# A change to a kernel

A Trainium2 kernel in raw Bass for eight cores. Each change is traced through the code before it is run; then its result is given, and at the end why.

## The inputs

The reference program's inputs, by name, type and shape, before any split over the cores:

~~~text
L0_attn_x: float32 [8, 256, 128]
L0_attn_W_q: float32 [128, 128]
L0_attn_W_k: float32 [128, 128]
L0_attn_W_v: float32 [128, 128]
L0_ffn_Wr1: float32 [128, 64]
L0_ffn_br1: float32 [64]
L0_ffn_ln_scale: float32 [64]
L0_ffn_ln_bias: float32 [64]
L0_ffn_Wr2: float32 [64, 8]
L0_ffn_br2: float32 [8]
L0_ffn_W1: float32 [8, 128, 1024]
L0_ffn_b1: float32 [8, 1024]
L0_ffn_W2: float32 [8, 512, 128]
L0_ffn_b2: float32 [8, 128]
L1_attn_conv1_w: float32 [512, 1, 5]
L1_attn_conv1_b: float32 [512]
L1_attn_conv2_w: float32 [128, 4, 5]
L1_attn_conv2_b: float32 [128]
L1_attn_ln0_g: float32 [128]
L1_attn_ln0_b: float32 [128]
L1_attn_Wq: float32 [4, 128, 128]
L1_attn_bq: float32 [4, 128]
L1_attn_Wk: float32 [4, 128, 128]
L1_attn_bk: float32 [4, 128]
L1_attn_Wv: float32 [4, 128, 128]
L1_attn_bv: float32 [4, 128]
L1_attn_lnA_g: float32 [4, 128]
L1_attn_lnA_b: float32 [4, 128]
L1_attn_W1: float32 [128, 512]
L1_attn_b1: float32 [512]
L1_attn_W2: float32 [512, 128]
L1_attn_b2: float32 [128]
L1_attn_ln2_g: float32 [128]
L1_attn_ln2_b: float32 [128]
L1_ffn_w1_w: float32 [512, 128]
L1_ffn_w1_s: float32 [512]
L1_ffn_w2_w: float32 [512, 128]
L1_ffn_w2_s: float32 [512]
L1_ffn_h1_w: float32 [512, 512]
L1_ffn_h1_s: float32 [512]
L1_ffn_h2_w: float32 [512, 512]
L1_ffn_h2_s: float32 [512]
L1_ffn_w3_w: float32 [128, 512]
L1_ffn_w3_s: float32 [128]
~~~

## The kernel

This version passes the check below. Parts that the changes do not touch are left out, as marked.

~~~python
from contextlib import ExitStack
import numpy as np
import concourse.bass as bass
from concourse import mybir
F32 = mybir.dt.float32
F32R = mybir.dt.float32r
ALU = mybir.AluOpType
ACT = mybir.ActivationFunctionType
AX = mybir.AxisListType
P = 128
CORES, N, D = 8, 256, 128
T = N // P
E, F = 8, 512
FC = F // P
R = D // 2
L = 4
HEADS = 16
HD = D // HEADS
TAPS, PAD = 5, 2
J = 4
STEPS = E * FC
W1SETS = 3
SLOTS = 5
YB = 3
ADDED = (0, 3, 2, 1, 4, 5, 6, 7)
READY = (3, 4, 2, 3, 4, 5, 6, 7)
FREED = {5: 2, 6: 3, 7: 4}
BIAS_AT = 4
# ... lines 29 to 37 stand in the diff
    def __init__(self, *parts):
        self.at, self.n = {}, 0
        for name, width in parts:
            self.at[name] = slice(self.n, self.n + width)
            self.n += width
    def __getitem__(self, name):
        return self.at[name]
FIRST = Cols(("xF", N), ("wkv", 2 * D))
SECOND = Cols(("wq", D), ("x_t", T * D), ("ident", P))
ROUTER = Cols(("wr1", R), ("br1", R), ("r_g", 1), ("r_b", 1), ("wr2", E), ("br2", E), ("number", E),
              ("e_b1", 2 * FC * E), ("e_b2", D))
EXPERT = Cols(("w1", 2 * F), ("w2", FC * D))
TERN = Cols(("w12", 2 * F), ("h1", FC * F), ("h2", FC * F), ("w3", FC * D))
TERN_CUTS = TERN["w3"].start // TERN_CUT
TERN_READY = {n: TERN[n].stop // TERN_CUT for n in ("w12", "h1", "h2")}
LATE = Cols(("c1_w", J * TAPS), ("c2_w", J * TAPS), ("c1_b", J), ("c2_b", 1), ("f_b1", FC), ("w1_s", FC), ("w2_s", FC),
            ("h1_s", FC), ("h2_s", FC), ("gain", L + 1), ("shift", L + 1), ("bq", L), ("swap", P), ("head", HEADS),
            ("head21", HEADS), ("headmask", D), ("cos_t", T * D), ("sin_t", T * D), ("cosF", N), ("sinF", N),
            ("ln2_g", D), ("ln2_b", D), ("w3_s", D))
ATT = Cols(*[(f"{i}{w}", n) for i in range(L) for w, n in (("kv", 2 * D), ("q", D), ("qsw", D))], ("f_w1", F), ("f_w2", F))
ROWS = Cols(("kv", L * 2 * D), ("f_b2", D))
class Steps:
    def __init__(self, sem, *steps):
        self.sem, self.first, self.count, self.n = sem, {}, dict(steps), 0
        for name, count in steps:
            assert name not in self.first
            self.first[name] = self.n
            self.n += count
    def after(self, name, k=0):
        return self.first[name] + k + 1
# ... lines 68 to 71 left out
def staggered(names):
    return sorted(((n, t) for n in names for t in range(T)), key=lambda x: names.index(x[0]) + 1.5 * x[1])
def norm_steps(before=(), ends=("apply",), order=abreast):
    return [(f"{n}{t}", 1) for n, t in order((*before, "stats", "aggr"))] + [(f"{n}{t}", 1) for t in range(T) for n in ends]
def handed_pe(i):
    return [*([("sumT", T), ("kv", T)] if i < L else []), ("hT", T)]
def handed_act(i):
    return [("sumF", T), ("nF0", 1), ("k0", 1), ("nF1", 1), ("k1", 1)] if i < L else [("lastF", T)]
def build(nc, a, out):
    ctx = ExitStack()
    with ctx:
        def sb(name, shape, dt=F32):
            return ctx.enter_context(nc.sbuf_tensor(name, shape, dt))
        def sem(name):
            return ctx.enter_context(nc.semaphore(name))
        bank = [ctx.enter_context(nc.psum_tensor(f"bank{i}", [P, 512], F32)) for i in range(8)]
# ... lines 88 to 92 left out
        late = sb("late", [P, LATE.n])
        att_w = sb("att_w", [P, ATT.n])
        rows = sb("rows", [1, ROWS.n])
        ident = second[:, SECOND["ident"]]
        x_t = second[:, SECOND["x_t"]].rearrange("p (t d) -> p t d", t=T)
        def col(name, k=0):
            at = LATE[name].start + k
            return late[:, at:at + 1]
# ... lines 101 to 108 left out
        warm = sb("warm", [P, 4])
# ... lines 110 to 128 left out
        which = sb("which", [P, T, E], mybir.dt.uint32)
# ... lines 130 to 132 left out
        both = sb("both", [P, T, E])
# ... lines 134 to 143 left out
        x2_t = sb("x2_t", [P, T, D])
        x2b_t = sb("x2b_t", [P, T, D])
        x2F = sb("x2F", [P, N + 2 * PAD])
        diag1 = sb("diag1", [P, len(C1_PE) * TAPS, P])
        diag2 = sb("diag2", [P, len(PE2), P])
        c1F = sb("c1F", [P, J, N + 2 * PAD])
        c2F = sb("c2F", [P, 2, N])
        c2P = sb("c2P", [P, N])
        tap = p[:].rearrange("p a c n -> p (a c) n")
        tap2 = [tap[:, TAPS + n if TAPS + n < 2 * FC else n, :] for n in range(len(POOL2) * 2)]
        def in_slots(slot, *shape):
            at, size = slot * EXPERT.n, int(np.prod(shape))
            v = expert[:].rearrange("p s n -> p (s n)")[:, at:at + size]
            return v.rearrange("p (a b) -> p a b", a=shape[0])
        gain_w, shift_w = (in_slots(SLOTS - 2, 2 * L, 2 * D)[:, n * L:(n + 1) * L, :] for n in range(2))
        q_w = in_slots(SLOTS - 2, 3 * L, 2 * D)[:, 2 * L:, :]
        kv_w = in_slots(0, L, 4 * D)
# ... lines 161 to 164 left out
        q_bias = sb("q_bias", [P, 2 * L])
# ... lines 166 to 190 left out
        set_pool = Steps(sem("set_pool"), *[(name, 1) for name in ("mean_of", "half", "eps0", "eps1", "eps2", "eps3", "eps4", "eps5", "ones", "pads", "x2pad", "warm",
                                                                   "offset", "centred")])
        q_scaled, q_biased = sem("q_scaled"), sem("q_biased")
        kv_scaled, kv_biased, kv_made, kv_kept = sem("kv_scaled"), sem("kv_biased"), sem("kv_made"), sem("kv_kept")
        mix_pe = Steps(sem("mix_pe"), ("k", T), ("q", T), ("v", T), ("mean", 1), ("T", T))
        mix_act = Steps(sem("mix_act"), ("k2", T), ("k", T), ("q2", T), ("x1hi", T), ("x1F", T))
        mix_vec = Steps(sem("mix_vec"), ("clipk", 1), ("clipq", 1), ("kv", T), ("q", T),
                        *norm_steps(before=("gated", "sum")), ("x1lo", T))
        mix_pool = Steps(sem("mix_pool"), ("rk", 1), ("rq", 1), ("rstd", 1))
        w1_hi, w1_lo, first_lo = sem("w1_hi"), sem("w1_lo"), sem("first_lo")
        route_pe = Steps(sem("route_pe"), ("h", 1), ("hT", 1), ("logit", 1), ("wT", 1), ("b2", 1))
        route_act = Steps(sem("route_act"), ("gelu", 1), ("lead", 1), ("wT", 1))
        route_vec = Steps(sem("route_vec"), ("stats", T), ("aggr", T), ("norm", T), ("best", T), ("which", T),
                          ("less", 1), ("whichf", 1), ("first", T), ("apart", T), ("both", T), ("twice", T), ("weight", 1),
                          ("acc", 1))
# ... lines 206 to 221 stand in the diff
                        ("h_t1", 1), *handed_pe(i + 1)) for i in range(L)]
        att_act = [Steps(sem(f"att_act{i}"), ("q0", 1), ("qsw0", 1), ("q1", 1), ("qp1", 1), ("qsw1", 1), ("hF0", 1), ("hF1", 1),
                         *handed_act(i + 1)) for i in range(L)]
        att_vec = [Steps(sem(f"att_vec{i}"), ("k0", 3), ("k1", 3), ("kmh", 1), ("q0", 2), ("qc1", 1), ("kvm", 1), ("qs1", 1),
                         ("den", 1), ("z", 1), *norm_steps(before=("oz", "sum"), order=staggered,
                                                           ends=("apply", "kv") if i + 1 < L else ("apply",))) for i in range(L)]
        att_pool = [Steps(sem(f"att_pool{i}"), ("kr0", 1), ("qp0", 1), ("rstd", T)) for i in range(L)]
        ffn_pe = Steps(sem("ffn_pe"), ("up", T * FC), ("down", T), ("T", T))
        ffn_act = Steps(sem("ffn_act"), ("gelu", T * FC))
        ffn_order = [(n[:-1], int(n[-1])) for n in (
            "istats0 iaggr0 igain0 istats1 iaggr1 iapply0 ostats0 igain1 oaggr0 "
            "iapply1 ostats1 oaggr1 oapply0 oapply1").split()]
        ffn_vec = Steps(sem("ffn_vec"), *[(f"{n}{t}", 1) for n, t in ffn_order])
        ffn_pool = Steps(sem("ffn_pool"), ("irstd", T), ("orstd", T))
        ter_pe = Steps(sem("ter_pe"), ("gu", FC), ("h1", FC), ("h2", FC), ("y", T))
        behind = [(n, c) for c in range(FC + 1) for n, c in ((0, c), (1, c - 1)) if 0 <= c < FC]
        ter_act = Steps(sem("ter_act"), ("x3hi", T), *[(("silu", "hAhi")[n] + str(c), 1) for n, c in behind], ("h1", FC), ("h2", FC))
        ter_vec = Steps(sem("ter_vec"), ("x3lo", T), *[(("h", "hAlo")[n] + str(c), 1) for n, c in behind],
                        *[(f"{n}{c}", 1) for c in range(FC) for n in ("hBhi", "hBlo")], *norm_steps(order=in_turn))
        ter_pool = Steps(sem("ter_pool"), ("rstd", T))
        block = ctx.enter_context(nc.Block())
        def norm_parts(dve, steps, src, eps, ready=None, tag=""):
            def stats(t):
                if ready:
                    ready(t)
                nc.vector.bn_stats(st[eps][:, t, 0:6], src[t]).then_inc(steps.sem, 1)
            def aggr(t):
                dve.wait_ge(steps.sem, steps.after(f"{tag}stats{t}"))
                dve.wait_ge(set_pool.sem, set_pool.after("eps3"))
                nc.vector.bn_aggr(mv[:, :, t], st[eps][:, t, :]).then_inc(steps.sem, 1)
            return {tag + "stats": stats, tag + "aggr": aggr}
        def norm_apply(dve, steps, src, dst, power, t, tag=""):
            dve.wait_ge(power.sem, power.after(tag + "rstd", min(t, power.count[tag + "rstd"] - 1)))
            nc.vector.tensor_scalar(dst[:, t, :], src[t], mv[:, 0, t:t + 1], rs[:, t:t + 1], ALU.subtract, ALU.mult).then_inc(steps.sem, 1)
        def normalise(dve, steps, src, dst, eps, power, before=(), ready=None, then=None, order=abreast):
            parts = (*before, *norm_parts(dve, steps, src, eps, ready).values())
            for part, t in order(parts):
                part(t)
            for t in range(T):
                norm_apply(dve, steps, src, dst, power, t)
# ... lines 262 to 268 left out
        def turn(pe, steps, src, dst, vec, name="apply", warm=None):
            for t in range(T):
                pe.wait_ge(vec.sem, vec.after(f"{name}{t}"))
                nc.tensor.transpose(dst[t][:, tile(t)], src[:, t, :], ident).then_inc(steps.sem, 1)
                if warm is not None and t < T - 1:
                    stay_warm(warm, 1)
        def hi_products(dst, whi, wlo, xhi, start):
            nc.tensor.matmul(dst, whi, xhi, start=start, stop=False)
            nc.tensor.matmul(dst, wlo, xhi, start=False, stop=False)
        def lo_product(dst, whi, xlo, stop):
            return nc.tensor.matmul(dst, whi, xlo, start=False, stop=stop)
        def stay_warm(dst, n):
            for _ in range(n):
                nc.tensor.matmul(dst[:, 0:P], mean_of[:], mean_of[:], start=True, stop=True)
        k0_bank, v0_bank, q0_bank, mean_bank, x1_bank = bank[0:2], bank[2:4], bank[4:6], bank[6], [bank[3], bank[2]]
        gate_bank, up_bank, route_bank = bank[4:6], bank[6:8], bank[2]
        y_bank = [[(bank[0], bank[1], bank[3])[e % YB][:, (e // YB % 2) * N + t * D:(e // YB % 2) * N + (t + 1) * D] for t in range(T)]
                  for e in range(E)]
        y_bank[E - 1][T - 1] = route_bank[:, 0:D]
# ... lines 288 to 294 stand in the diff
        up1_bank, down_bank = [bank[i] for i in (0, 1, 2, 7, 4, 3)], bank[5:7]
        tgate_bank, tup_bank = [bank[i] for i in (0, 1, 5, 3)], [bank[i] for i in (2, 7, 6, 4)]
        h1_bank, h2_bank, ty_bank = [bank[i] for i in (0, 2, 1, 7)], [bank[i] for i in (5, 6, 3, 4)], [bank[0], bank[2]]
        fw1, fw2 = att_w[:, ATT["f_w1"]], att_w[:, ATT["f_w2"]].rearrange("p (c d) -> p c d", c=FC)
        w3 = tern[:, TERN["w3"]].rearrange("p (c d) -> p c d", c=FC)
        def tern_cut(n):
            return slice(n * TERN_CUT, (n + 1) * TERN_CUT)
        def tw(v, name, k, c):
            at = TERN[name].start + k * F + c * P
            return v[:, at:at + P]
        @block.sync
        def _(sp):
            sp.dma_start(first[:], a["first"]).then_inc(first_got, 16)
            sp.dma_start(second[:], a["second"]).then_inc(second_got, 16)
# ... lines 309 to 311 left out
            for e in range(1, E):
                if e == SLOTS:
                    sp.dma_start(rows[:], a["rows"]).then_inc(rows_got, 16)
                    sp.dma_start(late[:], a["late"]).then_inc(late_got, 16)
# ... lines 316 to 325 left out
        def _(pe):
            xF, wkv, wq = first[:, FIRST["xF"]], first[:, FIRST["wkv"]], second[:, SECOND["wq"]]
            pe.wait_ge(set_pool.sem, set_pool.after("mean_of"))
# ... lines 329 to 338 left out
            for t in range(T):
                pe.wait_ge(mix_vec.sem, mix_vec.after("kv", t))
                mm = nc.tensor.matmul(mean_bank[:, 0:D], mean_of[:], kv_t[:, t, :], start=(t == 0), stop=(t == T - 1))
            mm.then_inc(mix_pe.sem, 1)
            stay_warm(up_bank[1], 12)
            turn(pe, mix_pe, x1_t, x1_bank, mix_vec, warm=up_bank[1])
            def down(s):
                e, j = divmod(s, FC)
                if j == 0 and e in FREED:
                    pe.wait_ge(moe_acc, T * (ADDED.index(FREED[e]) + 1))
# ... lines 349 to 352 left out
                pe.wait_ge(moe_p, s + 1)
                at = EXPERT["w2"].start + j * D
                apart = e == E - 1
                for t in range(T):
                    mm = nc.tensor.matmul(y_bank[e][t], p[:, e % 2, j, tile(t)], expert[:, e % SLOTS, at:at + D],
                                          start=(j == 0 and (t == 0 or apart)), stop=(j == FC - 1 and (t == T - 1 or apart)))
                    if j == FC - 1:
                        mm.then_inc(moe_y, 1)
            def route_h():
                pe.wait_ge(router_got, 16)
                pe.wait_ge(set_pool.sem, set_pool.after("ones"))
# ... lines 364 to 367 left out
                for t in range(T):
                    mm = nc.tensor.matmul(route_bank[:, t * R:(t + 1) * R], x1F[:, tile(t)], router[:, ROUTER["wr1"]],
                                          start=False, stop=(t == T - 1))
                mm.then_inc(route_pe.sem, 1)
            def route_turn():
                for t in range(T):
                    pe.wait_ge(route_vec.sem, route_vec.after("norm", t))
                    mm = nc.tensor.transpose(route_bank[0:R, N + t * P:N + (t + 1) * P], hn[:, t, :], ident)
                mm.then_inc(route_pe.sem, 1)
            def route_logits():
# ... lines 378 to 381 left out
                for t in range(T):
                    mm = nc.tensor.matmul(route_bank[:, t * E:(t + 1) * E], hT[:, tile(t)], router[0:R, ROUTER["wr2"]],
                                          start=False, stop=(t == T - 1))
                mm.then_inc(route_pe.sem, 1)
            def route_weights():
                pe.wait_ge(route_vec.sem, route_vec.after("weight"))
                for t in range(T):
                    mm = nc.tensor.transpose(route_bank[0:E, N + t * P:N + (t + 1) * P], wts[:, t, :], ident)
                mm.then_inc(route_pe.sem, 1)
            def route_bias():
                pe.wait_ge(route_act.sem, route_act.after("wT"))
                for t in range(T):
                    mm = nc.tensor.matmul(route_bank[:, tile(t)], wT[:, tile(t)], router[0:E, ROUTER["e_b2"]], start=True, stop=True)
                mm.then_inc(route_pe.sem, 1)
# ... lines 396 to 403 left out
            for s in range(STEPS):
# ... lines 405 to 416 left out
                if s >= 2:
                    pe.wait_ge(moe_p, s - 1)
# ... lines 419 to 426 left out
            for s in range(STEPS - LAG, STEPS):
                down(s)
            def kv_weights(i):
                pe.wait_ge(set_pool.sem, set_pool.after("centred"))
                pe.wait_ge(kv_scaled, 2 * i + 1)
                nc.tensor.matmul(kv_w_bank[i][:, 0:2 * D], centred[:], gain_w[:, i, :], start=True, stop=True)
            def kv_biases(i):
                pe.wait_ge(kv_biased, i + 1)
                nc.tensor.matmul(kv_w_bank[i][:, 2 * D:4 * D], ones[:], shift_w[:, i, :], start=True, stop=True).then_inc(kv_made, 1)
            def early_kv(i, m, act, vec, between=None):
                for t in range(T):
                    pe.wait_ge(vec.sem, vec.after(f"sum{t}"))
                    nc.tensor.transpose(sum_turned[t], sum_t[:, t, :], ident).then_inc(m.sem, 1)
                    if t == 0 and between:
                        between()
                pe.wait_ge(kv_kept, i + 1)
                for t in range(T):
                    pe.wait_ge(act.sem, act.after("sumF", t))
                    nc.tensor.matmul(kv_bank[t][:, 0:2 * D], sumF[:, t, :], kv_w[:, i, 0:2 * D], start=True, stop=True).then_inc(m.sem, 1)
            def q_shifted(layers):
                for i in layers:
                    nc.tensor.matmul(q_bias_bank[:, i:i + 1], att_w[:, ATT[f"{i}q"]], col("shift", i),
                                     start=True, stop=True).then_inc(q_biased, 1)
            for i in range(2):
                kv_weights(i)
                kv_biases(i)
# ... lines 453 to 459 stand in the diff
                pe.wait_ge(conv_act.sem, conv_act.after("x2F", t))
            pe.wait_ge(diags, len(C1_PE) * TAPS + len(PE2))
            pe.wait_ge(set_pool.sem, set_pool.after("x2pad"))
            for n in range(len(C1_PE)):
                for k in range(TAPS):
# ... lines 465 to 483 stand in the diff
            pe.wait_ge(att_got, 16)
            for i in range(L):
                m, act, vec, pool = att_pe[i], att_act[i], att_vec[i], att_pool[i]
                was_act = att_act[i - 1] if i else conv_act
                pe.wait_ge(q_scaled, i + 1)
                for t in range(T):
                    pe.wait_ge(was_act.sem, was_act.after(f"nF{t}"))
                    for n in range(2):
                        mm = nc.tensor.matmul(q_bank[t][:, tile(n)], q_w[:, i, tile(n)], nF[:, tile(t)], start=True, stop=True)
                    mm.then_inc(m.sem, 1)
                    pe.wait_ge(was_act.sem, was_act.after(f"k{t}"))
                    mm = nc.tensor.matmul(kmean, kg[:, t, :], mean_of[:, 0:1], start=(t == 0), stop=(t == T - 1))
                mm.then_inc(m.sem, 1)
                pe.wait_ge(pool.sem, pool.after("kr0"))
# ... lines 498 to 509 left out
                for t in range(T):
# ... lines 511 to 515 left out
                    nc.tensor.transpose(h_bank[t][:, tile(t)], hF[:, tile(t)], ident).then_inc(m.sem, 1)
                if i + 2 < L:
                    kv_weights(i + 2)
                    early_kv(i + 1, m, act, vec, lambda: kv_biases(i + 2))
                elif i + 1 < L:
# ... lines 521 to 527 left out
                turn(pe, m, xhat, turn_bank, vec, warm=q_bank[0])
            was_act = att_act[L - 1]
# ... lines 530 to 537 left out
            for t in range(T):
                nc.tensor.matmul(down_bank[t][:, 0:D], hF[:, tile(t)], ident, start=False, stop=False)
                for c in range(FC):
                    pe.wait_ge(ffn_act.sem, ffn_act.after("gelu", t * FC + c))
                    mm = nc.tensor.matmul(down_bank[t][:, 0:D], ffh[:, c, tile(t)], fw2[:, c, :], start=False, stop=(c == FC - 1))
                mm.then_inc(ffn_pe.sem, 1)
            stay_warm(up1_bank[0], 12)
            turn(pe, ffn_pe, x3_t, turn_bank, ffn_vec, "oapply", warm=up1_bank[0])
# ... lines 546 to 555 left out
            for name, dst, hi, lo, got, n in (("h1", h1_bank, hAhi, hAlo, (ter_act, "hAhi"), "hAlo"),
# ... lines 557 to 567 left out
                for c in range(FC):
                    for k in range(FC - LAST_K, FC):
# ... lines 570 to 572 left out
                        mm = lo_product(dst[c][:, 0:N], tw(thi, name, k, c), lo[:, k, :], k == FC - 1)
                    mm.then_inc(ter_pe.sem, 1)
                if name == "h1":
                    for t in range(T):
                        pe.wait_ge(ter_act.sem, ter_act.after("h1", t))
                        nc.tensor.matmul(ty_bank[t][:, 0:D], ident, x3_t[:, t, :], start=True, stop=False)
            pe.wait_ge(w3_scaled, 1)
            for t in range(T):
                for k in range(FC):
                    pe.wait_ge(ter_act.sem, ter_act.after("h2", k))
                    mm = nc.tensor.matmul(ty_bank[t][:, 0:D], h2[:, k, tile(t)], w3[:, k, :], start=False, stop=(k == FC - 1))
                mm.then_inc(ter_pe.sem, 1)
        @block.scalar
        def _(act):
            act.wait_ge(set_pool.sem, set_pool.after("warm"))
            nc.scalar.activation(warm[:, 1:2], warm[:, 0:1], ACT.Gelu_apprx_tanh)
            for n, (name, src) in enumerate((("k", k0_bank), ("q", q0_bank))):
                for t in range(T):
                    act.wait_ge(mix_pe.sem, mix_pe.after(name, t))
                    nc.scalar.activation(sq[:, n, t, :], src[t][:, 0:D], ACT.Square,
                                         accum_out=ssq[:, n, t:t + 1]).then_inc(mix_act.sem, 1)
                if name == "k":
                    for t in range(T):
                        nc.scalar.copy(k_sb[:, t, :], k0_bank[t][:, 0:D]).then_inc(mix_act.sem, 1)
            def split_w1(e, part):
# ... lines 598 to 601 left out
                nc.scalar.copy(w1hi[:, e % W1SETS, half], expert[:, e % SLOTS, EXPERT["w1"]][:, half]).then_inc(w1_hi, 1)
            split_w1(0, 0)
            split_w1(0, 1)
            for t in range(T):
                act.wait_ge(mix_pe.sem, mix_pe.after("T", t))
                nc.scalar.copy(x1hi[:, tile(t)], x1_bank[t][:, tile(t)]).then_inc(mix_act.sem, 1)
            for t in range(T):
                act.wait_ge(mix_vec.sem, mix_vec.after("x1lo", t))
                nc.scalar.copy(x1F[:, tile(t)], x1_bank[t][:, tile(t)]).then_inc(mix_act.sem, 1)
# ... lines 611 to 619 left out
            def route_wT():
                act.wait_ge(route_pe.sem, route_pe.after("wT"))
                nc.scalar.copy(wT[:], route_bank[0:E, N:2 * N]).then_inc(route_act.sem, 1)
            def split_tern(n):
                act.wait_ge(tern_got, 16)
                nc.scalar.copy(thi[:, tern_cut(n)], tern[:, tern_cut(n)]).then_inc(tern_hi, 1)
            def scaled_kv(i):
# ... lines 627 to 629 left out
                for dst, by in ((gain_w, "gain"), (shift_w, "shift")):
                    nc.scalar.mul(dst[:, i, :], att_w[:, ATT[f"{i}kv"]], col(by, i)).then_inc(kv_scaled, 1)
            def scaled_q(i):
                at = slice(ATT[f"{i}q"].start, ATT[f"{i}qsw"].stop)
                nc.scalar.mul(q_w[:, i, :], att_w[:, at], col("gain", i)).then_inc(q_scaled, 1)
            aside = {9: route_gelu, 15: route_lead, 20: route_wT, **{25 + i: lambda i=i: scaled_kv(i) for i in range(L)},
                     29: lambda: scaled_q(0)}
            for s in range(STEPS):
# ... lines 638 to 641 left out
                if s >= 2:
                    act.wait_ge(moe_p, s - 1)
                at = ROUTER["e_b1"].start + e * 2 * FC + FC + j
                nc.scalar.activation(g[:, s % 2, :], gate_bank[s % 2][:, 0:N], ACT.Gelu_apprx_tanh,
                                     bias=router[:, at:at + 1]).then_inc(moe_gelu, 1)
# ... lines 647 to 650 left out
            act.wait_ge(set_pool.sem, set_pool.after("warm"))
            nc.scalar.activation(warm[:, 1:2], warm[:, 0:1], ACT.Gelu)
            def keep_kv(i):
                act.wait_ge(kv_made, i + 1)
                nc.scalar.copy(kv_w[:, i, :], kv_w_bank[i][:]).then_inc(kv_kept, 1)
            def gained(i, t, src):
                return nc.scalar.activation(hF[:, tile(t)], src[:, tile(t)], ACT.Identity, scale=col("gain", i), bias=col("shift", i))
            def handed(i, m, pe, vec):
                if i < L:
                    for t in range(T):
                        act.wait_ge(pe.sem, pe.after("sumT", t))
                        nc.scalar.copy(sumF[:, t, :], sum_turned[t]).then_inc(m.sem, 1)
                if 1 <= i < L - 1:
                    keep_kv(i + 1)
                for t in range(T):
                    act.wait_ge(pe.sem, pe.after("hT", t))
                    if i < L:
                        nc.scalar.copy(nF[:, tile(t)], turn_bank[t][:, tile(t)]).then_inc(m.sem, 1)
                    else:
                        gained(i, t, turn_bank[t]).then_inc(m.sem, 1)
                    if i < L:
# ... lines 672 to 674 left out
            keep_kv(1)
            for t in range(T):
                act.wait_ge(conv_pe.sem, conv_pe.after("T", t))
                nc.scalar.copy(x2F[:, PAD + t * P:PAD + (t + 1) * P], turn_bank[t][:, tile(t)]).then_inc(conv_act.sem, 1)
            act.wait_ge(late_got, 16)
            act.wait_ge(set_pool.sem, set_pool.after("x2pad"))
            act.wait_ge(conv_act.sem, conv_act.after("x2F", T - 1))
            for k in range(TAPS):
                nc.scalar.mul(tap[:, k, :], x2F[:, k:k + N], col("c1_w", C1_POOL * TAPS + k)).then_inc(conv_act.sem, 1)
            inner = slice(PAD, PAD + N)
            for j in GELU_ORDER:
                if j in C1_PE:
                    act.wait_ge(conv_pe.sem, conv_pe.after("tap1", C1_PE.index(j)))
                elif j == C1_POOL:
# ... lines 689 to 695 stand in the diff
                    nc.scalar.mul(tap2[pool2.index(at)], c1F[:, at[0], at[1]:at[1] + N],
                                  col("c2_w", at[0] * TAPS + at[1])).then_inc(conv_act.sem, 1)
# ... lines 698 to 706 stand in the diff
                for t in range(T):
                    act.wait_ge(pe.sem, pe.after("q", t))
                    for n, dst in enumerate((qg, qsg)):
                        nc.scalar.activation(dst[:, tile(t)], q_bank[t][:, tile(n)], ACT.Gelu,
                                             bias=q_bias[:, n * L + i:n * L + i + 1]).then_inc(m.sem, 1)
                        if (t, n) == (1, 0):
                            act.wait_ge(m.sem, m.after("q1"))
                            nc.scalar.activation(qp[:, tile(1)], qg[:, tile(1)], ACT.Identity, bias=offset[:, 0:1]).then_inc(m.sem, 1)
                for t in range(T):
                    act.wait_ge(was_act.sem, was_act.after(f"nF{t}"))
                    gained(i, t, nF).then_inc(m.sem, 1)
                split_tern(i + 1)
                handed(i + 1, m, pe, att_vec[i])
            for n in range(T * FC):
                t, c = divmod(n, FC)
                act.wait_ge(ffn_pe.sem, ffn_pe.after("up", n))
                nc.scalar.activation(ffh[:, c, tile(t)], up1_bank[n % len(up1_bank)][:, 0:P], ACT.Gelu,
                                     bias=col("f_b1", c)).then_inc(ffn_act.sem, 1)
            nc.scalar.activation(warm[:, 2:3], warm[:, 0:1], ACT.Silu)
            for t in range(T):
                act.wait_ge(ffn_pe.sem, ffn_pe.after("T", t))
                nc.scalar.copy(x3hi[:, tile(t)], turn_bank[t][:, tile(t)]).then_inc(ter_act.sem, 1)
            for n, c in behind:
                if n == 0:
# ... lines 731 to 733 left out
                    nc.scalar.activation(u[:, c % 2, :], tgate_bank[c][:, 0:N], ACT.Silu, scale=col("w1_s", c)).then_inc(ter_act.sem, 1)
                else:
                    act.wait_ge(ter_vec.sem, ter_vec.after(f"h{c}"))
                    nc.scalar.copy(hAhi[:, c, :], ffh[:, c, :]).then_inc(ter_act.sem, 1)
            nc.scalar.activation(warm[:, 3:4], warm[:, 0:1], ACT.Gelu)
            for name, scale, src in (("h1", "h1_s", h1_bank), ("h2", "h2_s", h2_bank)):
                for c in range(FC):
# ... lines 741 to 743 left out
                    nc.scalar.activation(h2[:, c, :], src[c][:, 0:N], ACT.Gelu, scale=col(scale, c)).then_inc(ter_act.sem, 1)
        @block.vector
        def _(dve):
# ... lines 747 to 751 left out
            for t in range(T):
                dve.wait_ge(mix_act.sem, mix_act.after("k", t))
                dve.wait_ge(mix_pe.sem, mix_pe.after("v", t))
                nc.vector.scalar_tensor_tensor(out=kv_t[:, t, :], in0=v0_bank[t][:, 0:D], scalar=rn[:, 0, t:t + 1], in1=k_sb[:, t, :],
                                               op0=ALU.mult, op1=ALU.mult).then_inc(m.sem, 1)
            dve.wait_ge(mix_pool.sem, mix_pool.after("rq"))
            for t in range(T):
                nc.vector.tensor_scalar(q_t[:, t, :], q0_bank[t][:, 0:D], rn[:, 1, t:t + 1], None, ALU.mult).then_inc(m.sem, 1)
            dve.wait_ge(mix_pe.sem, mix_pe.after("mean"))
            sums = [sum_t[:, t, :] for t in range(T)]
            def gated(t):
                dve.wait_ge(m.sem, m.after("q", t))
                nc.vector.tensor_tensor(sums[t], q_t[:, t, :], mean_bank[:, 0:D], ALU.mult).then_inc(m.sem, 1)
            def with_x(t):
                dve.wait_ge(m.sem, m.after(f"gated{t}"))
                nc.vector.tensor_tensor(sums[t], sums[t], x_t[:, t, :], ALU.add).then_inc(m.sem, 1)
            def summed(t):
                dve.wait_ge(m.sem, m.after(f"sum{t}"))
# ... lines 770 to 789 left out
            def after(name, k=0):
                dve.wait_ge(route_vec.sem, route_vec.after(name, k))
            def route_hidden():
# ... lines 793 to 795 left out
                dve.wait_ge(set_pool.sem, set_pool.after("eps5"))
# ... lines 797 to 799 left out
            def route_norm():
                dve.wait_ge(route_pool.sem, route_pool.after("rstd"))
                for t in range(T):
                    nc.vector.tensor_scalar(hn[:, t, :], hidden[t], rmv[:, 0, t:t + 1], rrs[:, t:t + 1],
                                            ALU.subtract, ALU.mult).then_inc(route_vec.sem, 1)
# ... lines 805 to 819 left out
            def route_second():
                for dst, op in ((apart, ALU.subtract), (both, ALU.add)):
# ... lines 822 to 825 left out
            def route_weights():
                dve.wait_ge(route_act.sem, route_act.after("lead"))
                for t in range(T):
                    after("both", t)
                    nc.vector.scalar_tensor_tensor(out=twice[:, t, :], in0=apart[:, t, :], scalar=lead[:, t:t + 1], in1=both[:, t, :],
                                                   op0=ALU.mult, op1=ALU.add).then_inc(route_vec.sem, 1)
                after("twice", T - 1)
                nc.vector.tensor_scalar(wts[:], twice[:], 0.5, None, ALU.mult).then_inc(route_vec.sem, 1)
            def add_bias():
                dve.wait_ge(route_pe.sem, route_pe.after("b2"))
                dve.wait_ge(moe_acc, T * ADDED.index(BIAS_AT))
                nc.vector.tensor_tensor(acc[:], tokens(route_bank[:, 0:N]), acc[:], ALU.add).then_inc(route_vec.sem, 1)
            def add_tile(e, t):
                n = ADDED.index(e)
# ... lines 840 to 846 left out
                nc.vector.scalar_tensor_tensor(out=acc[:, t, :], in0=y_bank[e][t], scalar=wts[:, t, e:e + 1],
                                               in1=(x1_t if n == 0 else acc)[:, t, :], op0=ALU.mult, op1=ALU.add).then_inc(moe_acc, 1)
            def add(e):
                for t in range(T):
                    add_tile(e, t)
            def kv_bias(i):
                dve.wait_ge(rows_got, 16)
                dve.wait_ge(kv_scaled, 2 * i + 2)
                at = ROWS["kv"].start + i * 2 * D
                nc.vector.tensor_tensor(shift_w[0:1, i, :], shift_w[0:1, i, :], rows[0:1, at:at + 2 * D], ALU.add).then_inc(kv_biased, 1)
            def diagonals():
                dve.wait_ge(late_got, 16)
                for n, j in enumerate(C1_PE):
                    for k in range(TAPS):
                        nc.vector.tensor_scalar(diag1[:, n * TAPS + k, :], ident, col("c1_w", j * TAPS + k), None,
                                                ALU.mult).then_inc(diags, 1)
                        yield
                for n, (j, k) in enumerate(PE2):
                    nc.vector.tensor_scalar(diag2[:, n, :], ident, col("c2_w", j * TAPS + k), None, ALU.mult).then_inc(diags, 1)
                    yield
            making = diagonals()
            aside = {2: [route_hidden], 5: [route_norm], 12: [route_best], 13: [route_which], 14: [route_first], 15: [route_second], 17: [route_weights],
                     18: [lambda: add(0)], 19: [lambda: add(3)], 20: [lambda: add(2)], 22: [lambda: add(1)], 23: [add_bias],
                     24: [lambda: add(4)], 26: [lambda: kv_bias(0)], 27: [lambda: add(5), lambda: kv_bias(1)], 28: [lambda: kv_bias(2)],
                     29: [lambda: kv_bias(3)], 30: [lambda: add(6)]}
            MAKE_FROM = 15
            for s in range(STEPS):
                e, j = divmod(s, FC)
                if e >= 2 and j < 2:
                    dve.wait_ge(moe_y, T * (e - 1))
                dve.wait_ge(moe_up, s + 1)
                dve.wait_ge(moe_gelu, s + 1)
                at = ROUTER["e_b1"].start + e * 2 * FC + j
                nc.vector.scalar_tensor_tensor(out=p[:, e % 2, j, :], in0=up_bank[s % 2][:, 0:N], scalar=router[:, at:at + 1],
                                               in1=g[:, s % 2, :], op0=ALU.add, op1=ALU.mult).then_inc(moe_p, 1)
                for f in aside.get(s, ()):
                    f()
                if s >= MAKE_FROM:
# ... lines 885 to 906 stand in the diff
            nc.vector.tensor_tensor(q_bias[:, 0:L], q_bias_bank[:, 0:L], late[:, at:at + L], ALU.add).then_inc(m.sem, 1)
            for n, (j, k) in enumerate(VEC2):
                so_far, w = vec_bank[:, (n % 2) * N:(n % 2 + 1) * N], col("c2_w", j * TAPS + k)
                c2 = c2F[:, 0, :] if n == len(VEC2) - 2 else so_far
                dve.wait_ge(conv_act.sem, conv_act.after(f"gelu{j}"))
                if n == 0:
                    nc.vector.tensor_scalar(c2, c1F[:, j, k:k + N], w, col("c2_b"), ALU.mult, ALU.add).then_inc(m.sem, 1)
                elif n == 1:
                    nc.vector.tensor_scalar(c2, c1F[:, j, k:k + N], w, None, ALU.mult).then_inc(m.sem, 1)
                else:
# ... lines 917 to 926 stand in the diff
                    nc.vector.scalar_tensor_tensor(out=kv_p[:, t, :], in0=kv_bank[t][:, 0:2 * D], scalar=rs[:, t:t + 1],
                                                   in1=kv_w[:, i, 2 * D:4 * D], op0=ALU.mult, op1=ALU.add).then_inc(m.sem, 1)
                return kv if i < L else None
            def conv_sum(t):
                dve.wait_ge(conv_pe.sem, conv_pe.after("sum", t))
                nc.vector.tensor_tensor(sums[t], c2_bank[t][:, 0:D], x2_t[:, t, :], ALU.add).then_inc(conv_vec.sem, 1)
            def conv_summed(t):
                dve.wait_ge(conv_vec.sem, conv_vec.after(f"sum{t}"))
            normalise(dve, m, sums, xhat, 1e-12, conv_pool, (conv_sum,), conv_summed, then=kv_scaled_by(0, m, conv_pe),
                      order=staggered)
            cos_t, sin_t = (tokens(late[:, LATE[n]]) for n in ("cos_t", "sin_t"))
            for i in range(L):
                m, pe, act = att_vec[i], att_pe[i], att_act[i]
                was_act = att_act[i - 1] if i else conv_act
                def turned_k(t):
                    dve.wait_ge(was_act.sem, was_act.after(f"k{t}"))
                    for odd in range(2):
                        nc.vector.scalar_tensor_tensor(out=ks[:, t, odd::2], in0=kg[:, t, 1 - odd::2], scalar=0.21, in1=sin_t[:, t, odd::2],
                                                       op0=ALU.add, op1=ALU.mult).then_inc(m.sem, 1)
                    nc.vector.scalar_tensor_tensor(out=kc[:, t, :], in0=kg[:, t, :], scalar=0.21, in1=cos_t[:, t, :],
                                                   op0=ALU.add, op1=ALU.mult).then_inc(m.sem, 1)
                def turned_q(t, part):
                    dst, src, at, by = ((qc, qg, "q", "cosF"), (qs, qsg, "qsw", "sinF"))[part]
                    dve.wait_ge(act.sem, act.after(f"{at}{t}"))
                    nc.vector.scalar_tensor_tensor(out=dst[:, tile(t)], in0=src[:, tile(t)], scalar=0.21, in1=late[:, LATE[by]][:, tile(t)],
                                                   op0=ALU.add, op1=ALU.mult).then_inc(m.sem, 1)
# ... lines 953 to 955 left out
                nc.vector.scalar_tensor_tensor(out=kmh[:], in0=late[:, LATE["head"]], scalar=kmean, in1=late[:, LATE["head21"]],
                                               op0=ALU.mult, op1=ALU.add).then_inc(m.sem, 1)
# ... lines 958 to 961 left out
                nc.vector.tensor_tensor(kvm[:], kvm_bank[:, 0:D], late[:, LATE["headmask"]], ALU.mult).then_inc(m.sem, 1)
                turned_q(1, 1)
                dve.wait_ge(pe.sem, pe.after("den", 1))
                nc.vector.tensor_scalar(z[:], den, 1e-6, None, ALU.add).then_inc(m.sem, 1)
                dve.wait_ge(m.sem, m.after("den"))
                nc.vector.reciprocal(z[:], z[:]).then_inc(m.sem, 1)
                def divided(t):
                    dve.wait_ge(m.sem, m.after("z"))
                    dve.wait_ge(pe.sem, pe.after(f"o{t}"))
                    nc.vector.tensor_tensor(sums[t].rearrange("p (h e) -> p h e", e=HD), o_bank[t][:, 0:D].rearrange("p (h e) -> p h e", e=HD),
                                            z[:, t * HEADS:(t + 1) * HEADS].unsqueeze(2).to_broadcast([P, HEADS, HD]),
                                            ALU.mult).then_inc(m.sem, 1)
                def with_h(t):
                    dve.wait_ge(m.sem, m.after(f"oz{t}"))
                    dve.wait_ge(pe.sem, pe.after(f"h_t{t}"))
                    nc.vector.tensor_tensor(sums[t], sums[t], h_bank[t][:, tile(t)], ALU.add).then_inc(m.sem, 1)
# ... lines 978 to 989 left out
            def with_gain(t):
                dve.wait_ge(m.sem, m.after(f"iaggr{t}"))
                nc.vector.scalar_tensor_tensor(out=xhat[:, t, :], in0=downs[t], scalar=mv[:, 0, t:t + 1], in1=late[:, LATE["ln2_g"]],
                                               op0=ALU.subtract, op1=ALU.mult).then_inc(m.sem, 1)
            def with_shift(t):
# ... lines 995 to 998 left out
                nc.vector.scalar_tensor_tensor(out=sums[t], in0=xhat[:, t, :], scalar=rs[:, t:t + 1], in1=x2b_t[:, t, :],
                                               op0=ALU.mult, op1=ALU.add).then_inc(m.sem, 1)
# ... lines 1001 to 1009 left out
            for t in range(T):
                dve.wait_ge(ter_act.sem, ter_act.after("x3hi", t))
                nc.vector.tensor_tensor(x3lo[:, tile(t)], turn_bank[t][:, tile(t)], x3hi[:, tile(t)].bitcast(F32),
                                        ALU.subtract).then_inc(m.sem, 1)
            split_tern(TERN_CUTS - 2)
            for n, c in behind:
                if n == 0:
                    dve.wait_ge(ter_act.sem, ter_act.after(f"silu{c}"))
                    nc.vector.scalar_tensor_tensor(out=ffh[:, c, :], in0=tup_bank[c][:, 0:N], scalar=col("w2_s", c), in1=u[:, c % 2, :],
                                                   op0=ALU.mult, op1=ALU.mult).then_inc(m.sem, 1)
# ... lines 1020 to 1024 left out
            nc.vector.tensor_tensor(w3, w3, late[:, LATE["w3_s"]].unsqueeze(1).to_broadcast([P, FC, D]), ALU.mult).then_inc(w3_scaled, 1)
# ... lines 1026 to 1034 left out
        def _(pool):
            nc.gpsimd.memset(mean_of[:], 1.0 / N).then_inc(set_pool.sem, 1)
            nc.gpsimd.memset(minus_half[:], -0.5).then_inc(set_pool.sem, 1)
            for stats, m2 in ((st[1e-5], 1e-5 * D), (st[1e-12], 1e-12 * D), (rstat[0], 1e-6 * R)):
                nc.gpsimd.memset(stats[:, :, 6:8], 0.0).then_inc(set_pool.sem, 1)
                nc.gpsimd.memset(stats[:, :, 8:9], m2).then_inc(set_pool.sem, 1)
            nc.gpsimd.memset(ones[:], 1.0).then_inc(set_pool.sem, 1)
            nc.gpsimd.memset(c1F[:], 0.0).then_inc(set_pool.sem, 1)
            nc.gpsimd.memset(x2F[:], 0.0).then_inc(set_pool.sem, 1)
            nc.gpsimd.memset(warm[:], 0.0).then_inc(set_pool.sem, 1)
            nc.gpsimd.memset(offset[:], 0.21).then_inc(set_pool.sem, 1)
            pool.wait_ge(set_pool.sem, set_pool.after("half"))
# ... lines 1047 to 1056 left out
            for e in range(1, E):
# ... lines 1058 to 1060 left out
                if e == 6:
                    pool.wait_ge(second_got, 16)
                    nc.gpsimd.tensor_scalar(centred[:], ident, 1.0 / D, None, ALU.subtract).then_inc(set_pool.sem, 1)
# ... lines 1064 to 1066 left out
            c1 = c1F[:, C1_POOL, PAD:PAD + N]
# ... lines 1068 to 1070 left out
                    pool.wait_ge(conv_pool.sem, conv_pool.after("tap1", k - 2))
# ... lines 1072 to 1075 left out
                    pool.wait_ge(conv_pool.sem, conv_pool.after("tap2", n - 2))
# ... lines 1077 to 1160 left out
~~~

## The check

Each version is built for the chip and then run in the instruction-level simulator with its race detector on. The run must end, and the outputs must be finite and agree with the reference within bounds. A version can fail by a data race, a semaphore race, a deadlock, NaN or inf, wrong values, a read of memory that it has not written, or a refusal by the build. The simulator fills memory that was never written with NaN and refuses most reads of bytes that still belong to an earlier tile. The race detector takes semaphore waits and drains, with what follows from them, as order. Queue order serves between TensorE's matmuls and transposes, except in the row-tile case below; on another engine it does not order a compute instruction's write after an earlier compute instruction's read, whatever the distance. It also counts as data races, when nothing orders them, two engines on one PSUM bank and 32-partition quadrant, reads included; two matmuls from different row tiles of one tiling mode into one bank and quadrant; and two Pool instructions in which different Q7 cores both read or both write the same 16 partitions, the cores being counted from each operand's start partition. A wait on an engine's compute instruction covers its earlier compute instructions. Most reads of SBUF or PSUM bytes last written under another tensor's name are refused, padding included.

## Change 1, to the kernel above

~~~diff
--- before.py
+++ after.py
@@ -29,9 +29,9 @@
 LAG = 2
 C1_PE, C1_VEC, C1_POOL = (0, 3), 1, 2
 GELU_ORDER = (1, 0, 2, 3)
-PE2 = [(0, 0), (0, 1), (0, 2), (0, 3), (0, 4), (3, 0), (3, 1), (3, 2)]
-VEC2 = [(1, 2), (1, 3), (1, 4), (2, 2), (2, 3), (2, 4), (3, 3), (3, 4)]
-POOL2 = {0: [(1, 0), (1, 1)], 3: [(2, 0), (2, 1)]}
+PE2 = [(0, 0), (0, 1), (0, 2), (0, 3), (3, 0), (3, 1), (3, 2)]
+VEC2 = [(1, 2), (1, 3), (1, 4), (0, 4), (2, 2), (2, 3), (2, 4), (3, 3), (3, 4)]
+POOL2 = {0: [(1, 0), (1, 1)], 2: [(2, 0), (2, 1)]}
 TERN_CUT = 1024
 LAST_K = 2
 class Cols:
@@ -206,16 +206,16 @@
         route_pool = Steps(sem("route_pool"), ("rstd", 1))
         moe_gate, moe_up, moe_gelu, moe_p = sem("moe_gate"), sem("moe_up"), sem("moe_gelu"), sem("moe_p")
         moe_y, moe_acc = sem("moe_y"), sem("moe_acc")
-        diags = sem("diags")
+        diags, x2_edges = sem("diags"), sem("x2_edges")
         x2_vec = Steps(sem("x2_vec"), *norm_steps())
         x2_pool = Steps(sem("x2_pool"), ("rstd", 1), ("x2b", 1))
         tern_hi, tern_lo = sem("tern_hi"), sem("tern_lo")
         pool2 = [at for j in GELU_ORDER for at in POOL2.get(j, ())]
-        conv_pe = Steps(sem("conv_pe"), ("T", T), ("tap1", len(C1_PE)), ("sum", T), *handed_pe(0))
+        conv_pe = Steps(sem("conv_pe"), ("T", T), ("T_vec", 1), ("tap1", len(C1_PE)), ("sum", T), *handed_pe(0))
         conv_act = Steps(sem("conv_act"), ("x2F", T), ("tap", TAPS),
                          *[x for j in GELU_ORDER for x in ((f"gelu{j}", 1), *((f"tap{at}", 1) for at in POOL2.get(j, ())))],
-                         *handed_act(0))
-        conv_vec = Steps(sem("conv_vec"), ("tap1", TAPS), ("q_bias", 1), ("tap2", len(VEC2)), ("both", 1), ("q_bias_sw", 1),
+                         ("q_bias_sw", 1), *handed_act(0))
+        conv_vec = Steps(sem("conv_vec"), ("tap1", TAPS), ("q_bias", 1), ("tap2", len(VEC2)), ("both", 1),
                          *norm_steps(before=("sum",), ends=("apply", "kv"), order=staggered))
         conv_pool = Steps(sem("conv_pool"), ("tap1", TAPS - 1), ("tap2", len(pool2) - 1), ("rstd", T))
         att_pe = [Steps(sem(f"att_pe{i}"), ("q", T), ("kmean", 1), ("kvm", 1), ("den", T), ("o0", 1), ("h_t0", 1), ("o1", 1),
@@ -288,7 +288,7 @@
         turn_bank = [bank[4], bank[3]]
         sum_turned = [bank[4][:, 0:P], bank[3][:, N:N + P]]
         kv_w_bank, q_bias_bank = [bank[5]] + [bank[6]] * (L - 1), bank[2]
-        conv_bank, c2_bank, vec_bank = [bank[5], bank[0]], bank[6:8], bank[1]
+        conv_bank, c2_bank, vec_bank, x2_vec_bank = [bank[5], bank[0]], bank[6:8], bank[1], bank[7][:, 0:N + 2 * PAD]
         kv_bank, q_bank, small_bank, kvm_bank = bank[0:2], [bank[2], bank[7]], bank[5], bank[6]
         o_bank, h_bank = q_bank, turn_bank
         kmean, den = small_bank[:, 0:1], small_bank[:, 32:32 + T * HEADS]
@@ -453,7 +453,10 @@
             pe.wait_ge(moe_acc, T * E)
             q_shifted(range(L // 2))
             pe.wait_ge(kv_kept, 1)
-            turn(pe, conv_pe, x2_t, turn_bank, x2_vec, warm=kv_w_bank[0])
+            turn(pe, conv_pe, x2_t, turn_bank, x2_vec)
+            for t in range(T):
+                mm = nc.tensor.transpose(x2_vec_bank[:, PAD + t * P:PAD + (t + 1) * P], x2_t[:, t, :], ident)
+            mm.then_inc(conv_pe.sem, 1)
             q_shifted(range(L // 2, L))
             pe.wait_ge(kv_kept, 2)
             for t in range(T):
@@ -465,19 +468,19 @@
                     mm = nc.tensor.matmul(conv_bank[n][:, 0:N], diag1[:, n * TAPS + k, :], x2F[:, k:k + N],
                                           start=(k == 0), stop=(k == TAPS - 1))
                 mm.then_inc(conv_pe.sem, 1)
+            pe.wait_ge(conv_vec.sem, conv_vec.after("tap1", TAPS - 1))
             for n, (j, k) in enumerate(PE2):
                 pe.wait_ge(conv_act.sem, conv_act.after(f"gelu{j}"))
                 for t in range(T):
                     nc.tensor.matmul(c2_bank[t][:, 0:D], c1F[:, j, t * P + k:t * P + k + P], diag2[:, n, :],
                                      start=(n == 0), stop=False)
-            pe.wait_ge(conv_vec.sem, conv_vec.after("q_bias"))
-            nc.tensor.matmul(q_bias_bank[:, L:2 * L], late[:, LATE["swap"]], q_bias[:, 0:L], start=True, stop=True).then_inc(q_biased, 1)
             pe.wait_ge(conv_pool.sem, conv_pool.after("tap2", len(pool2) - 2))
             for t in range(T):
                 nc.tensor.matmul(c2_bank[t][:, 0:D], c2P[:, tile(t)], ident, start=False, stop=False)
             pe.wait_ge(conv_vec.sem, conv_vec.after("both"))
             for t in range(T):
                 nc.tensor.matmul(c2_bank[t][:, 0:D], c2F[:, 1, tile(t)], ident, start=False, stop=True).then_inc(conv_pe.sem, 1)
+            nc.tensor.matmul(q_bias_bank[:, L:2 * L], late[:, LATE["swap"]], q_bias[:, 0:L], start=True, stop=True).then_inc(q_biased, 1)
             pe.wait_ge(conv_act.sem, conv_act.after(f"gelu{GELU_ORDER[-1]}"))
             early_kv(0, conv_pe, conv_act, conv_vec)
             turn(pe, conv_pe, xhat, turn_bank, conv_vec, warm=conv_bank[0])
@@ -689,7 +692,7 @@
                     act.wait_ge(conv_pool.sem, conv_pool.after("tap1", TAPS - 2))
                 else:
                     act.wait_ge(conv_vec.sem, conv_vec.after("tap1", TAPS - 1))
-                src = c1F[:, j, inner] if j == C1_POOL else (conv_bank[C1_PE.index(j)] if j in C1_PE else vec_bank)[:, 0:N]
+                src = conv_bank[C1_PE.index(j)][:, 0:N] if j in C1_PE else c1F[:, j, inner]
                 nc.scalar.activation(c1F[:, j, inner], src, ACT.Gelu, bias=col("c1_b", j)).then_inc(conv_act.sem, 1)
                 for at in POOL2.get(j, ()):
                     act.wait_ge(conv_act.sem, conv_act.after(f"gelu{at[0]}"))
@@ -698,9 +701,11 @@
             for i in range(1, L):
                 scaled_q(i)
             split_tern(0)
+            act.wait_ge(q_biased, L + 1)
+            nc.scalar.copy(q_bias[:, L:2 * L], q_bias_bank[:, L:2 * L]).then_inc(conv_act.sem, 1)
             handed(0, conv_act, conv_pe, conv_vec)
             act.wait_ge(set_pool.sem, set_pool.after("offset"))
-            act.wait_ge(conv_vec.sem, conv_vec.after("q_bias_sw"))
+            act.wait_ge(conv_act.sem, conv_act.after("q_bias_sw"))
             for i in range(L):
                 m, pe = att_act[i], att_pe[i]
                 was_act = att_act[i - 1] if i else conv_act
@@ -885,22 +890,25 @@
                     next(making, None)
             for _ in making:
                 pass
+            dve.wait_ge(moe_p, STEPS)
+            for at in (0, PAD + N):
+                nc.vector.memset(x2_vec_bank[:, at:at + PAD], 0.0).then_inc(x2_edges, 1)
             def last_expert(t):
                 add_tile(E - 1, t)
             def added(t):
                 dve.wait_ge(moe_acc, T * (E - 1) + t + 1)
             normalise(dve, x2_vec, [acc[:, t, :] for t in range(T)], x2_t, 1e-5, x2_pool, (last_expert,), added)
             m = conv_vec
-            for t in range(T):
-                dve.wait_ge(conv_act.sem, conv_act.after("x2F", t))
-            dve.wait_ge(set_pool.sem, set_pool.after("x2pad"))
+            dve.wait_ge(conv_pe.sem, conv_pe.after("T_vec"))
+            dve.wait_ge(set_pool.sem, set_pool.after("pads"))
+            dve.wait_ge(x2_edges, 2)
             for k in range(TAPS):
-                c1, w = vec_bank[:, 0:N], col("c1_w", C1_VEC * TAPS + k)
+                c1, w = c1F[:, C1_VEC, PAD:PAD + N], col("c1_w", C1_VEC * TAPS + k)
                 if k == 0:
-                    nc.vector.tensor_scalar(c1, x2F[:, 0:N], w, None, ALU.mult).then_inc(m.sem, 1)
+                    nc.vector.tensor_scalar(c1, x2_vec_bank[:, 0:N], w, None, ALU.mult).then_inc(m.sem, 1)
                 else:
                     dve.wait_ge(m.sem, m.after("tap1", k - 1))
-                    nc.vector.scalar_tensor_tensor(out=c1, in0=x2F[:, k:k + N], scalar=w, in1=c1,
+                    nc.vector.scalar_tensor_tensor(out=c1, in0=x2_vec_bank[:, k:k + N], scalar=w, in1=c1,
                                                    op0=ALU.mult, op1=ALU.add).then_inc(m.sem, 1)
             dve.wait_ge(q_biased, L)
             at = LATE["bq"].start
@@ -917,10 +925,9 @@
                     dve.wait_ge(m.sem, m.after("tap2", n - 2))
                     nc.vector.scalar_tensor_tensor(out=c2, in0=c1F[:, j, k:k + N], scalar=w, in1=so_far,
                                                    op0=ALU.mult, op1=ALU.add).then_inc(m.sem, 1)
+            last = (len(VEC2) - 1) % 2 * N
             dve.wait_ge(m.sem, m.after("tap2", len(VEC2) - 1))
-            nc.vector.tensor_tensor(c2F[:, 1, :], vec_bank[:, N:2 * N], c2F[:, 0, :], ALU.add).then_inc(m.sem, 1)
-            dve.wait_ge(q_biased, L + 1)
-            nc.vector.tensor_copy(q_bias[:, L:2 * L], q_bias_bank[:, L:2 * L]).then_inc(m.sem, 1)
+            nc.vector.tensor_tensor(c2F[:, 1, :], vec_bank[:, last:last + N], c2F[:, 0, :], ALU.add).then_inc(m.sem, 1)
             def kv_scaled_by(i, m, pe):
                 def kv(t):
                     dve.wait_ge(pe.sem, pe.after("kv", t))
~~~

### Trace

1. The diff, hunk by hunk.
 - Tap lists: (0,4) moves from `PE2` to `VEC2` (7 and 9 entries). The `POOL2` key 3 becomes 2.
 - Steps: new sem `x2_edges`; `conv_pe` gains `T_vec`; `q_bias_sw` moves from `conv_vec` to `conv_act`.
 - Banks: `x2_vec_bank` is `bank[7][:, 0:260]`.
 - PE: warm-up dropped from the turn; two transposes into bank 7; a wait on `conv_vec` tap1 before the c2 products; the swap matmul moves after the `sum` products, and its `q_bias` wait goes.
 - ACT: the gelu source for channel 1 becomes `c1F`; a copy of `q_bias_bank[:, L:2L]` is added; the later wait changes.
 - DVE: two PSUM memsets; tap1 reads bank 7 and accumulates in `c1F`; waits on x2F and x2pad are replaced; the last half is computed; the q_bias copy goes.

2. Coverage of taps. PE2 has (0,0..3),(3,0..2), which is 7. VEC2 has (1,2..4),(0,4),(2,2..4),(3,3..4), which is 9. POOL2 has (1,0),(1,1),(2,0),(2,1), which is 4. The sum is 20 = J*TAPS with no repeat. `diag2` has 7 slices, `diagonals` makes 10+7=17, and PE waits for 17.

3. POOL2 moved to gelu2. `pool2` keeps the order (1,0),(1,1),(2,0),(2,1). `tap2` indexes are 5, 6, 7 and, for n=3 (5+3 is not below 8), 3. Does ACT overwrite tap 3 while Pool still reads it in tap1? At j=2 ACT waits `conv_pool.after("tap1", TAPS - 2)`, which is the fourth and last of Pool's tap1 steps, before gelu2 and therefore before (2,1) is written. The (2,*) multiplies wait for `gelu2`, issued just before. The `conv_act` order is gelu1, gelu0, its two taps, gelu2, its two taps, gelu3, and the loop issues them in that order. Pool's tap2 lines are left out, but its names and their order are unchanged.

4. Memsets in bank 7. Who used bank 7 last? `up_bank[1]`, for s=31. DVE waited `moe_up` 32, so PE's write is done, and `dve.wait_ge(moe_p, STEPS)` (32) orders DVE's own read before the memset. PE's printed work afterwards, up to its transposes, is `down` (banks 1 and 2), `kv_weights`/`kv_biases` in banks 5 and 6, and `q_shifted` in bank 2. ACT's gate reads are in banks 4 and 5. Some lines of the PE's expert loop are left out. The memset is fp32 on VectorE into PSUM, which is legal. The columns are 0:2 and 258:260, 1040 bytes in all, inside one bank.

5. Transposes against memsets. No PE wait names `x2_edges`; does anything order the memsets before the transposes? `turn` waits x2_vec `apply0` and `apply1`, later DVE instructions than both memsets, and a wait covers the engine's earlier ones. Targets are columns 2:130 and 130:258. Would a transpose erase the zero edges? The Trainium skill's PSUM page says that a first matmul clears written bits over the bank, not data, and that VectorE can read bytes so left. So 0:2 and 258:260 stay 0.0, under the name bank7.

6. DVE tap1. `T_vec` is position 2, so its wait is 3: T0, T1, then the single increment on the second transpose. k=0 reads 0:256, k=2 reads 2:258 and k=4 reads 4:260; all are written. The output is `c1F[:, 1, 2:258]`. Pool's memset of c1F is step `pads`, and DVE waits for it. Each k>0 waits for k-1, and its inputs are one PSUM and one SBUF tensor, so the limit of one PSUM tensor holds. The scalar is in `late`, for which DVE waited in `diagonals`.

7. Bank 7 while DVE reads it. PE is at q_shifted (bank 2), then at the conv products in banks 5 and 0. `c2_bank[1]` is bank 7, and its first matmul follows `pe.wait_ge(conv_vec.sem, conv_vec.after("tap1", TAPS - 1))`, value 5. ACT's `keep_kv(1)` reads bank 6. Nothing overlaps. Bank 6 for `c2_bank[0]` is behind `kv_kept` 2.

8. ACT gelu1: it waits for conv_vec tap1 5, then works in place on c1F; the pads around it remain zero. VEC2's readers wait for `gelu1`.

9. VEC2 by hand. n=0 writes bank 1 columns 0:256, n=1 writes 256:512, n=2 adds on half 0 after waiting for n=0. n=7 is len-2: it reads half 1 and writes `c2F[:, 0]`. n=8 reads and writes half 0. `last` is 8%2*256=0, so `both` adds half 0 to c2F[0] after the wait for n=8, which covers n=7. Even and odd chains are both included. Does bank 1 have an old user? y_bank[7][0], which DVE itself read and which x2's chain orders. PE's next write is `kv_bank[1]`, after conv_vec `sum`.

10. Swap matmul without its `q_bias` wait. It reads `q_bias[:, 0:L]` and clears bits in bank 2, which DVE reads for q_bias. PE has waited for conv_vec `both`, whose position is after `q_bias` and tap2. That gives both the data and the end of DVE's read of bank 2.

11. ACT copy. `q_biased` reaches 4 by q_shifted and 5 by the swap, all from PE in order, so the DVE wait at 4 and the ACT wait at 5 are unambiguous. ACT reads bank 2 columns 4:8. Could PE's attention product in `q_bank[0]` (bank 2) collide with it? PE waits for conv_act `nF0`, a later step than `q_bias_sw`. Later bias reads by ACT need columns 0:4 from DVE also: the chain is DVE q_bias, `both`, PE swap, `q_biased` 5, ACT. That closes without a direct wait.

12. Cycle search. ACT stops at q_biased 5; PE's swap needs all four gelus (c2 products), Pool's tap2 and DVE's `both`. ACT issues every gelu and Pool tap before it stops, and `both` needs gelus only. PE's extra wait on tap1 needs T_vec, pads and the edges, none behind it. DVE's `conv_sum` needs conv_pe `sum`, which comes before the swap. No cycle appears.

13. Removed waits. DVE's x2F wait protected only its x2F read, which is gone; the x2pad wait likewise. Removing the warm-up only takes a bank 5 write away. Counts: conv_vec 5+1+9+1 then the norm steps; code order agrees.

14. Weighing. The riskiest new access is bank 7, shared by DVE memsets, PE transposes, DVE taps and the c2 products; `moe_p` 32, the `apply` waits, `T_vec` and the tap1 wait close it in turn. No fault was found; what remains open is only left-out lines that might touch bank 7. The forecast is that the check is passed.

Verdict before the run: it passes the check (chance of passing: 89 in 100).

### Result

The version passed the check. It also gave the right result on a Trainium2 chip.

## Why change 1 passed

A near version failed with a data race:

~~~text
RaceCondition: Single-core race (core 0)
WRITE(bank7) without proper synchronization with prior op READ(bank7) which is DVE instruction #108, but this WRITE is only synchronized with DVE instructions through #101.
Prior Instruction I-1678 : DVE TensorScalarPtr wait:S[moe_gelu]>=32 out=[dt.float32@p_set+1792:[[2048, 128], [1, 256]]] in=[dt.float32@bank7_set:[[512, 128], [1, 256]], dt.float32@router_set+213:[[346, 128], [1, 1]], dt.float32@g_set+256:[[512, 128], [1, 256]]] op0=AluOpType.add reverse0=False op1=AluOpType.mult reverse1=False apply_transpose=False is_tensor_scalar_addr=False is_scalar_tensor_tensor=True is_tensor_tensor_scan=False negate_second_output=False  update:S[moe_p]++1
[cut]
~~~

From that version to this one:

~~~diff
--- before.py
+++ after.py
@@ -207,5 +207,5 @@
         moe_gate, moe_up, moe_gelu, moe_p = sem("moe_gate"), sem("moe_up"), sem("moe_gelu"), sem("moe_p")
         moe_y, moe_acc = sem("moe_y"), sem("moe_acc")
-        diags = sem("diags")
+        diags, x2_edges = sem("diags"), sem("x2_edges")
         x2_vec = Steps(sem("x2_vec"), *norm_steps())
         x2_pool = Steps(sem("x2_pool"), ("rstd", 1), ("x2b", 1))
@@ -891,6 +891,7 @@
             for _ in making:
                 pass
+            dve.wait_ge(moe_p, STEPS)
             for at in (0, PAD + N):
-                nc.vector.memset(x2_vec_bank[:, at:at + PAD], 0.0)
+                nc.vector.memset(x2_vec_bank[:, at:at + PAD], 0.0).then_inc(x2_edges, 1)
             def last_expert(t):
                 add_tile(E - 1, t)
@@ -901,4 +902,5 @@
             dve.wait_ge(conv_pe.sem, conv_pe.after("T_vec"))
             dve.wait_ge(set_pool.sem, set_pool.after("pads"))
+            dve.wait_ge(x2_edges, 2)
             for k in range(TAPS):
                 c1, w = c1F[:, C1_VEC, PAD:PAD + N], col("c1_w", C1_VEC * TAPS + k)
~~~

The place most likely to break is bank 7, `up_bank[1]` of the expert loop and now `x2_vec_bank`. DVE's product for s=31 reads it through `in0=up_bank[s % 2][:, 0:N]` and signals `moe_p`; soon afterwards DVE writes columns 0:2 and 258:260 of the same bank with two memsets. The rule comes from the check: on an engine other than TensorE, queue order does not order a write after an earlier read. `dve.wait_ge(moe_p, STEPS)`, value 32, supplies that order.

The near version lacks this wait. Its message names a WRITE(bank7) against a DVE `TensorScalarPtr` that waited `moe_gelu` >= 32, read bank7 and increments `moe_p`: the s=31 product, DVE instruction #108, while the write was synchronized only through #101. The writing instruction is not printed; it is likely the first memset, whose columns 0:2 lie inside the product's 0:256, while 258:260 do not.

The near version also lacks the increments on `x2_edges` and `dve.wait_ge(x2_edges, 2)`, which name directly the order of the taps' edge reads after the memsets. By the printed rules that order already follows from `T_vec`: PE signals it after waiting for x2_vec `apply1`, a later DVE instruction than both memsets, and a wait covers the engine's earlier ones. The message does not concern that pair, and no run here shows whether the `x2_edges` wait is needed.

The trace in hindsight. Step 4 decided it: it names DVE's own s=31 read of bank 7 and closes it with `moe_p` 32, the line that the near version lacks. Step 6 says of 0:256, 2:258 and 4:260 that "all are written" without giving the order for the edges; step 5's `apply` waits together with `T_vec` supply it, so step 14's list closes without `dve.wait_ge(x2_edges, 2)`. Two details are wrong without changing the verdict. In step 4, 1040 bytes is the size of the whole 260-column view; the two memsets write only 16 bytes per partition. In step 12, `both` does not need gelus only: it also stands behind DVE's waits for its tap1 inputs and for `q_biased` 4, none of which depends on the swap. Steps 3 and 4 rested partly on left-out lines, Pool's tap2 code and the PE's expert loop; the simulator pass settles both doubts for this schedule of the check, and the chip gave the right result.

To carry over. When bytes of a PSUM bank get a new write on VectorE after that engine's own earlier read of the same bytes, look for a semaphore wait or an explicit drain covering that read; queue order there does not serve in this check.
